# Sharing the masked key-block builds between VectorE and GpSimd, and interleaving mask transposes with weight transposes in the second setup block

A Trainium2 kernel in raw Bass, reviewed for correctness before it was run.

## The reference

~~~python
import numpy as np
import jax
import jax.numpy as jnp
def _softmax(x, axis=-1):
    return jax.nn.softmax(x, axis=axis)
def _gelu(x):
    return jax.nn.gelu(x, approximate=True)
def _silu(x):
    return jax.nn.silu(x)
def _sigmoid(x):
    return jax.nn.sigmoid(x)
def _layernorm(x, axis=-1, eps=1e-05):
    m = jnp.mean(x, axis=axis, keepdims=True)
    v = jnp.var(x, axis=axis, keepdims=True)
    return (x - m) / jnp.sqrt(v + eps)
def _scatter_add(tgt, idx, src, axis=0):
    return tgt.at[idx].add(src)
def _segment_sum(src, seg, n):
    return jax.ops.segment_sum(src, seg, n)
kernel_name = 'mk_xattn_ffn_d2_seqx_r4_8f4743'
def setup_inputs(seed: int=0):
    np.random.seed(seed)
    _w = jnp.asarray
    def _rec_inputs():
        import jax
        import jax.numpy as jnp
        _rk = jax.random.key(seed)
        x = -0.0002928 + 1 * jax.random.normal(jax.random.fold_in(_rk, 1), (4, 1024, 256), jnp.float32)
        _lenS = 1024 - jax.random.randint(jax.random.fold_in(_rk, 7), (4,), 0, max(1, 1024 // 4) + 1, jnp.int32)
        _lenS2 = 77 - jax.random.randint(jax.random.fold_in(_rk, 8), (4,), 0, max(1, 77 // 4) + 1, jnp.int32)
        _ctx_1024P = jax.random.normal(jax.random.fold_in(_rk, 11), (4, 16, 256), jnp.float32)
        _ctx_1024c = jax.random.dirichlet(jax.random.fold_in(_rk, 511), 0.3 * jnp.ones((16,), jnp.float32), (4, 77))
        _ctx_1024t = jnp.einsum('bsk,bkd->bsd', _ctx_1024c, _ctx_1024P)
        _ctx_1024t = _ctx_1024t * jax.lax.rsqrt(jnp.mean(jnp.square(_ctx_1024t)) + 1e-12) * 0.953939
        ctx_1024 = 4.13588e-05 + 0.999923 * (_ctx_1024t + 0.3 * jax.random.normal(jax.random.fold_in(_rk, 611), (4, 77, 256), jnp.float32))
        _validS = jnp.arange(1024)[None, :] < _lenS[:, None]
        _validS2 = jnp.arange(77)[None, :] < _lenS2[:, None]
        _causal = jnp.tril(jnp.ones((1024, 1024), dtype=bool))
        mask_BxSxS2_ik0 = jnp.where(jnp.broadcast_to(_validS2[:, None, :], (4, 1024, 77)), 0, 1).astype(jnp.int32)
        return (x, ctx_1024, mask_BxSxS2_ik0)
    x, ctx_1024, mask_BxSxS2_ik0 = _rec_inputs()
    def _L0_xattn_setup():
        import jax, jax.numpy as jnp
        import numpy as np
        HIDDEN = 256
        NUM_HEADS = 16
        HEAD_DIM = HIDDEN // NUM_HEADS
        SCALE = 1.0 / float(np.sqrt(HEAD_DIM))
        key = jax.random.key(seed)
        ks = jax.random.split(key, 10)
        B, SQ, SKV = (2, 512, 1024)
        init = 0.02
        return {'query_states': jax.random.normal(ks[0], (B, SQ, HIDDEN), dtype=jnp.float32), 'key_value_states': jax.random.normal(ks[1], (B, SKV, HIDDEN), dtype=jnp.float32), 'Wq': jax.random.normal(ks[2], (HIDDEN, HIDDEN), dtype=jnp.float32) * init, 'bq': jnp.zeros((HIDDEN,), dtype=jnp.float32), 'Wk': jax.random.normal(ks[3], (HIDDEN, HIDDEN), dtype=jnp.float32) * init, 'bk': jnp.zeros((HIDDEN,), dtype=jnp.float32), 'Wv': jax.random.normal(ks[4], (HIDDEN, HIDDEN), dtype=jnp.float32) * init, 'bv': jnp.zeros((HIDDEN,), dtype=jnp.float32), 'Wo': jax.random.normal(ks[5], (HIDDEN, HIDDEN), dtype=jnp.float32) * init, 'bo': jnp.zeros((HIDDEN,), dtype=jnp.float32)}
    _L0_xattn_all = _L0_xattn_setup()
    _L0_xattn_in = {k: v for k, v in _L0_xattn_all.items() if k in ('Wq', 'bq', 'Wk', 'bk', 'Wv', 'bv', 'Wo', 'bo')}
    del _L0_xattn_all
    def _L0_ffn_setup():
        import jax, jax.numpy as jnp
        import numpy as np
        B, S, D_MODEL, D_FF = (4, 512, 256, 1024)
        def _quantum_transform(hidden, theta, w_real, w_imag):
            imag = w_imag * jnp.sin(theta + hidden * 0.1)
            quantum_phase = jnp.cos(theta) * w_real + jnp.sin(theta) * w_imag
            return hidden + quantum_phase * imag * 0.1
        key = jax.random.key(seed)
        ks = jax.random.split(key, 8)
        return {'x': jax.random.normal(ks[0], (B, S, D_MODEL), dtype=jnp.float32), 'W1': jax.random.normal(ks[1], (D_MODEL, D_FF), dtype=jnp.float32) * (1.0 / np.sqrt(D_MODEL)), 'b1': jnp.zeros((D_FF,), dtype=jnp.float32), 'quantum_phases': jax.random.normal(ks[2], (D_FF,), dtype=jnp.float32) * (2.0 * np.pi), 'quantum_weights_real': jax.random.normal(ks[3], (D_FF,), dtype=jnp.float32) * 0.1, 'quantum_weights_imag': jax.random.normal(ks[4], (D_FF,), dtype=jnp.float32) * 0.1, 'W2': jax.random.normal(ks[5], (D_FF, D_MODEL), dtype=jnp.float32) * (1.0 / np.sqrt(D_FF)), 'b2': jnp.zeros((D_MODEL,), dtype=jnp.float32)}
    _L0_ffn_all = _L0_ffn_setup()
    _L0_ffn_in = {k: v for k, v in _L0_ffn_all.items() if k in ('W1', 'b1', 'quantum_phases', 'quantum_weights_real', 'quantum_weights_imag', 'W2', 'b2')}
    del _L0_ffn_all
    def _L1_xattn_setup():
        import jax, jax.numpy as jnp
        import numpy as np
        B, NKV, NQ, D, H = (4, 512, 256, 256, 16)
        HD = D // H
        key = jax.random.key(seed)
        ks = jax.random.split(key, 9)
        s = 0.02
        return {'x': jax.random.normal(ks[0], (B, NKV, D), jnp.float32), 'y': jax.random.normal(ks[1], (B, NQ, D), jnp.float32), 'mask': jax.random.randint(ks[2], (B, NQ, NKV), 0, 2, jnp.int32), 'W_kv': jax.random.normal(ks[3], (D, 2 * D), jnp.float32) * s, 'b_kv': jnp.zeros((2 * D,), jnp.float32), 'W_q': jax.random.normal(ks[4], (D, D), jnp.float32) * s, 'b_q': jnp.zeros((D,), jnp.float32), 'W_o': jax.random.normal(ks[5], (D, D), jnp.float32) * s, 'b_o': jnp.zeros((D,), jnp.float32)}
    _L1_xattn_all = _L1_xattn_setup()
    _L1_xattn_in = {k: v for k, v in _L1_xattn_all.items() if k in ('W_kv', 'b_kv', 'W_q', 'b_q', 'W_o', 'b_o')}
    del _L1_xattn_all
    def _L1_ffn_setup():
        import jax, jax.numpy as jnp
        import numpy as np
        BLOCK = 16
        _GRID = jnp.array([0.0, 0.5, 1.0, 1.5, 2.0, 3.0, 4.0, 6.0], dtype=jnp.float32)
        _MID = jnp.array([0.25, 0.75, 1.25, 1.75, 2.5, 3.5, 5.0], dtype=jnp.float32)
        def fp4_quant_dequant(x):
            shape = x.shape
            xb = x.reshape(shape[:-1] + (shape[-1] // BLOCK, BLOCK))
            scale = jnp.max(jnp.abs(xb), axis=-1, keepdims=True) / 6.0
            scale = jnp.maximum(scale, jnp.float32(1e-12))
            xn = xb / scale
            idx = jnp.searchsorted(_MID, jnp.abs(xn))
            q = _GRID[idx] * jnp.sign(xn) * scale
            return q.reshape(shape)
        def fp4_linear(x, w):
            xq = fp4_quant_dequant(x)
            wq = fp4_quant_dequant(w)
            return jnp.einsum('bsk,nk->bsn', xq, wq)
        key = jax.random.key(seed)
        k1, k2, k3, k4 = jax.random.split(key, 4)
        H, I = (256, 704)
        x = jax.random.normal(k1, (4, 1024, H), dtype=jnp.float32)
        w_gate = jax.random.normal(k2, (I, H), dtype=jnp.float32) * 0.02
        w_up = jax.random.normal(k3, (I, H), dtype=jnp.float32) * 0.02
        w_down = jax.random.normal(k4, (H, I), dtype=jnp.float32) * 0.02
        return {'x': x, 'w_gate': w_gate, 'w_up': w_up, 'w_down': w_down}
    _L1_ffn_all = _L1_ffn_setup()
    _L1_ffn_in = {k: v for k, v in _L1_ffn_all.items() if k in ('w_gate', 'w_up', 'w_down')}
    del _L1_ffn_all
    return {'x': x, 'ctx_1024': ctx_1024, 'mask_BxSxS2_ik0': mask_BxSxS2_ik0, 'L0_xattn_Wq': _L0_xattn_in['Wq'], 'L0_xattn_bq': _L0_xattn_in['bq'], 'L0_xattn_Wk': _L0_xattn_in['Wk'], 'L0_xattn_bk': _L0_xattn_in['bk'], 'L0_xattn_Wv': _L0_xattn_in['Wv'], 'L0_xattn_bv': _L0_xattn_in['bv'], 'L0_xattn_Wo': _L0_xattn_in['Wo'], 'L0_xattn_bo': _L0_xattn_in['bo'], 'L0_ffn_W1': _L0_ffn_in['W1'], 'L0_ffn_b1': _L0_ffn_in['b1'], 'L0_ffn_quantum_phases': _L0_ffn_in['quantum_phases'], 'L0_ffn_quantum_weights_real': _L0_ffn_in['quantum_weights_real'], 'L0_ffn_quantum_weights_imag': _L0_ffn_in['quantum_weights_imag'], 'L0_ffn_W2': _L0_ffn_in['W2'], 'L0_ffn_b2': _L0_ffn_in['b2'], 'L1_xattn_W_kv': _L1_xattn_in['W_kv'], 'L1_xattn_b_kv': _L1_xattn_in['b_kv'], 'L1_xattn_W_q': _L1_xattn_in['W_q'], 'L1_xattn_b_q': _L1_xattn_in['b_q'], 'L1_xattn_W_o': _L1_xattn_in['W_o'], 'L1_xattn_b_o': _L1_xattn_in['b_o'], 'L1_ffn_w_gate': _L1_ffn_in['w_gate'], 'L1_ffn_w_up': _L1_ffn_in['w_up'], 'L1_ffn_w_down': _L1_ffn_in['w_down']}
def reference(x, ctx_1024, mask_BxSxS2_ik0, L0_xattn_Wq, L0_xattn_bq, L0_xattn_Wk, L0_xattn_bk, L0_xattn_Wv, L0_xattn_bv, L0_xattn_Wo, L0_xattn_bo, L0_ffn_W1, L0_ffn_b1, L0_ffn_quantum_phases, L0_ffn_quantum_weights_real, L0_ffn_quantum_weights_imag, L0_ffn_W2, L0_ffn_b2, L1_xattn_W_kv, L1_xattn_b_kv, L1_xattn_W_q, L1_xattn_b_q, L1_xattn_W_o, L1_xattn_b_o, L1_ffn_w_gate, L1_ffn_w_up, L1_ffn_w_down):
    import jax
    import jax.numpy as jnp
    def _L0_xattn_ref(query_states, key_value_states, Wq, bq, Wk, bk, Wv, bv, Wo, bo):
        import jax, jax.numpy as jnp
        import numpy as np
        HIDDEN = 256
        NUM_HEADS = 16
        HEAD_DIM = HIDDEN // NUM_HEADS
        SCALE = 1.0 / float(np.sqrt(HEAD_DIM))
        B, SQ, _ = query_states.shape
        _, SKV, _ = key_value_states.shape
        q = query_states @ Wq.T + bq
        k = key_value_states @ Wk.T + bk
        v = key_value_states @ Wv.T + bv
        q = q.reshape(B, SQ, NUM_HEADS, HEAD_DIM).transpose(0, 2, 1, 3) * SCALE
        k = k.reshape(B, SKV, NUM_HEADS, HEAD_DIM).transpose(0, 2, 1, 3)
        v = v.reshape(B, SKV, NUM_HEADS, HEAD_DIM).transpose(0, 2, 1, 3)
        scores = jnp.einsum('bhqd,bhkd->bhqk', q, k)
        attn = jax.nn.softmax(scores, axis=-1)
        ctx = jnp.einsum('bhqk,bhkd->bhqd', attn, v)
        ctx = ctx.transpose(0, 2, 1, 3).reshape(B, SQ, HIDDEN)
        return ctx @ Wo.T + bo
    def _L0_ffn_ref(x, W1, b1, quantum_phases, quantum_weights_real, quantum_weights_imag, W2, b2):
        import jax, jax.numpy as jnp
        import numpy as np
        B, S, D_MODEL, D_FF = (4, 512, 256, 1024)
        def _quantum_transform(hidden, theta, w_real, w_imag):
            imag = w_imag * jnp.sin(theta + hidden * 0.1)
            quantum_phase = jnp.cos(theta) * w_real + jnp.sin(theta) * w_imag
            return hidden + quantum_phase * imag * 0.1
        hidden = jnp.einsum('bsd,df->bsf', x, W1) + b1
        q = _quantum_transform(hidden, quantum_phases, quantum_weights_real, quantum_weights_imag)
        act = jax.nn.relu(q)
        return jnp.einsum('bsf,fd->bsd', act, W2) + b2
    def _L1_xattn_ref(x, y, mask, W_kv, b_kv, W_q, b_q, W_o, b_o):
        import jax, jax.numpy as jnp
        import numpy as np
        B, NKV, NQ, D, H = (4, 512, 256, 256, 16)
        HD = D // H
        b, nkv, _ = x.shape
        nq = y.shape[1]
        kv = x @ W_kv + b_kv
        q = y @ W_q + b_q
        kv = kv.reshape(b, nkv, H, 2 * HD).transpose(0, 2, 1, 3)
        q = q.reshape(b, nq, H, HD).transpose(0, 2, 1, 3)
        k, v = (kv[..., :HD], kv[..., HD:])
        scores = jnp.einsum('bhqd,bhkd->bhqk', q, k) / jnp.sqrt(jnp.float32(HD))
        scores = jnp.where(mask[:, None, :, :] == 0, jnp.float32(-1e+20), scores)
        attn = jax.nn.softmax(scores, axis=-1)
        vals = jnp.einsum('bhqk,bhkd->bhqd', attn, v)
        vals = vals.transpose(0, 2, 1, 3).reshape(b, nq, D)
        return vals @ W_o + b_o
    def _L1_ffn_ref(x, w_gate, w_up, w_down):
        import jax, jax.numpy as jnp
        import numpy as np
        BLOCK = 16
        _GRID = jnp.array([0.0, 0.5, 1.0, 1.5, 2.0, 3.0, 4.0, 6.0], dtype=jnp.float32)
        _MID = jnp.array([0.25, 0.75, 1.25, 1.75, 2.5, 3.5, 5.0], dtype=jnp.float32)
        def fp4_quant_dequant(x):
            shape = x.shape
            xb = x.reshape(shape[:-1] + (shape[-1] // BLOCK, BLOCK))
            scale = jnp.max(jnp.abs(xb), axis=-1, keepdims=True) / 6.0
            scale = jnp.maximum(scale, jnp.float32(1e-12))
            xn = xb / scale
            idx = jnp.searchsorted(_MID, jnp.abs(xn))
            q = _GRID[idx] * jnp.sign(xn) * scale
            return q.reshape(shape)
        def fp4_linear(x, w):
            xq = fp4_quant_dequant(x)
            wq = fp4_quant_dequant(w)
            return jnp.einsum('bsk,nk->bsn', xq, wq)
        gate = fp4_linear(x, w_gate)
        y = fp4_linear(x, w_up)
        h = jax.nn.silu(gate) * y
        return fp4_linear(h, w_down)
    x = x + _L0_xattn_ref(_layernorm(x, axis=-1), ctx_1024, L0_xattn_Wq, L0_xattn_bq, L0_xattn_Wk, L0_xattn_bk, L0_xattn_Wv, L0_xattn_bv, L0_xattn_Wo, L0_xattn_bo)
    x = x + _L0_ffn_ref(_layernorm(x, axis=-1), L0_ffn_W1, L0_ffn_b1, L0_ffn_quantum_phases, L0_ffn_quantum_weights_real, L0_ffn_quantum_weights_imag, L0_ffn_W2, L0_ffn_b2)
    x = x + _L1_xattn_ref(ctx_1024, _layernorm(x, axis=-1), mask_BxSxS2_ik0, L1_xattn_W_kv, L1_xattn_b_kv, L1_xattn_W_q, L1_xattn_b_q, L1_xattn_W_o, L1_xattn_b_o)
    x = x + _L1_ffn_ref(_layernorm(x, axis=-1), L1_ffn_w_gate, L1_ffn_w_up, L1_ffn_w_down)
    return x
_drawn_inputs = setup_inputs
def setup_inputs(seed=0):
    import zlib
    import numpy as np
    out = dict(_drawn_inputs(seed))
    spreads = {'L0_xattn_bq': (0.0, 0.8),
     'L0_xattn_bk': (0.0, 2.0),
     'L0_xattn_bv': (0.0, 0.1),
     'L0_xattn_bo': (0.0, 0.1),
     'L0_ffn_b1': (0.0, 0.1),
     'L0_ffn_b2': (0.0, 0.1),
     'L1_xattn_b_kv': (0.0, 0.314),
     'L1_xattn_b_q': (0.0, 2.0),
     'L1_xattn_b_o': (0.0, 0.1)}
    factors = {'L0_xattn_Wq': 8.0,
     'L0_xattn_Wk': 8.0,
     'L0_ffn_quantum_phases': 8.0,
     'L0_ffn_quantum_weights_real': 35.628,
     'L0_ffn_quantum_weights_imag': 8.0,
     'L1_xattn_W_q': 21.365}
    for name, (base, spread) in spreads.items():
        noise = np.random.default_rng([zlib.crc32(name.encode()), seed]).standard_normal(out[name].shape)
        drawn = base * np.exp(spread * noise) if base else spread * noise
        out[name] = jnp.asarray(drawn.astype(out[name].dtype))
    for name, factor in factors.items():
        out[name] = (out[name] * factor).astype(out[name].dtype)
    return out
~~~

## The kernel before

This version passed the check below.

Parts that the change does not touch are left out, as marked.

~~~python
from contextlib import ExitStack
import concourse.bass as bass
from concourse import mybir
P = 128
ALU = mybir.AluOpType
ACT = mybir.ActivationFunctionType
AX = mybir.AxisListType
F32 = mybir.dt.float32
BF16 = mybir.dt.bfloat16
I32 = mybir.dt.int32
F32R = mybir.dt.float32r
B, S, D, KV = 4, 1024, 256, 77
H, HD = 16, 16
FF0, FF1 = 1024, 704
KC = D // P
R = S // P
T = B * R
HK = H * KV
NCH = -(-HK // P)
HKP = NCH * P
CH = [c * P // KV for c in range(NCH)]
NJ = 3
VW = HD + 1
QB = 16
V_SLOTS = [(c, h, max(CH[c], 8 * h), min(CH[c] + NJ, 8 * h + 8)) for c in range(NCH) for h in range(KC)
           if CH[c] < 8 * h + 8 and CH[c] + NJ > 8 * h]
NF1 = -(-FF1 // P)
SCORE_BANKS = [(0, 6), (6, 12), (12, 16)]
EXP_GROUPS = [(0, 4), (4, 8), (8, 10)]
MAGIC = 1.5 * 2.0 ** 23
TWO_PI = 6.283185307179586
PI_IN = 3.1415925
MASKED = -1e20
ATT_FIRST, ATT_LAST, ATT_LOOP_FROM, ATT_LOOP_TO = -3, T + 2, 5, T - 3
GU_COLS = 2 * NF1 * D
W4_COLS = GU_COLS + KC * NF1 * P
W4_PIECES = ATT_LOOP_TO - ATT_LOOP_FROM
PIECE = W4_COLS // W4_PIECES
PB = PIECE // QB
assert PB * QB * W4_PIECES == W4_COLS
C_BQ, C_BK, C_BV, C_B1, C_TH, C_WR, C_WI, C_END = 0, 4, 8, 12, 20, 28, 36, 44
def valid(t, n=T):
    return not isinstance(t, int) or 0 <= t < n
def wait(eng, sem, count):
    if not isinstance(count, int) or count > 0:
        eng.wait_ge(sem, count)
def run_steps(eng, step, first, last, loop_from, loop_to, before_loop=None):
    assert (loop_to - loop_from) % 2 == 0
    for i in range(first, loop_from):
        step(i, i % 2)
    if before_loop:
        before_loop()
    with eng.Fori(0, (loop_to - loop_from) // 2) as pair:
        step(2 * pair + loop_from, loop_from % 2)
# ... lines 55 to 57 left out
def build(nc, x_in, ctx_in, mask_in, att0_in, att1_in, w1_in, w2_in, w4_in, cols_in, rows_in,
          blockmask_in, headmask_in, ident_in, out):
    with ExitStack() as ctx:
        def sb(name, shape, dt=F32):
            return ctx.enter_context(nc.sbuf_tensor(name, shape, dt))
        def sem(name):
            return ctx.enter_context(nc.semaphore(name))
        x = sb("x", [P, T, D])
        ident = sb("ident", [P, P])
        identb = sb("identb", [P, P], BF16)
        keyident = sb("keyident", [KV, 6 * KV], BF16)
        cols = sb("cols", [P, C_END])
# ... lines 70 to 74 left out
        vblk = sb("vblk", [P, B, NCH * NJ * VW])
        mbT = sb("mbT", [KV, T * P], BF16)
        w4 = sb("w4", [P, W4_COLS])
        expo = sb("expo", [P, 2])
# ... lines 79 to 86 left out
        def own(stack, name, shape, dt=F32):
            g[name] = stack.enter_context(nc.sbuf_tensor(name, shape, dt))
# ... lines 89 to 108 left out
class ContextBlocks:
    def __init__(self, nc, sem, g, l, ctx, psK, psVT, psV):
        self.nc, self.g, self.l, self.psK, self.psVT, self.psV = nc, g, l, psK, psVT, psV
        self.k_mm, self.kT_ready, self.vT_mm, self.vT_ready, self.v_mm, self.vblk_done = (
            sem(f"b{l}_{n}") for n in ("k_mm", "kT_ready", "vT_mm", "vT_ready", "v_mm", "vblk_done"))
        self.bias_mm, self.bias_done, self.kT_low, self.wo_high = (
            sem(f"b{l}_{n}") for n in ("bias_mm", "bias_done", "kT_low", "wo_high"))
        self.kT = ctx.enter_context(nc.sbuf_tensor(f"b{l}_kT", [P, KC, B * KV], F32))
        self.kTs = ctx.enter_context(nc.sbuf_tensor(f"b{l}_kTs", [P, 2, KC, B * KV], F32R))
        self.vT = ctx.enter_context(nc.sbuf_tensor(f"b{l}_vT", [P, KC, B, 3 * KV], F32))
    def products(self, pe):
        nc, l, ctxT, wat, cols = self.nc, self.l, self.g["ctxT"], self.g["wat"][self.l], self.g["cols"]
        for ps, c0, done in ((self.psK, D, self.k_mm), (self.psVT, 3 * D, self.vT_mm)):
            for h in range(KC):
                for k in range(KC):
                    mm = nc.tensor.matmul(ps[h][:, 0:B * KV], wat[:, k, c0 + h * P:c0 + (h + 1) * P], ctxT[:, k, :],
                                          start=(k == 0), stop=(k == KC - 1))
                mm.then_inc(done, 1)
        for k in range(KC):
            mm = nc.tensor.matmul(self.psV[1][:, 0:D],
                                  cols[:, C_BV + 2 * l + k:C_BV + 2 * l + k + 1].broadcast_to([P, P]),
                                  wat[:, k, 2 * D:3 * D], start=(k == 0), stop=(k == KC - 1))
        mm.then_inc(self.bias_mm, 1)
    def value_transposes(self, pe):
        pe.wait_ge(self.vT_ready, KC)
        for n, (c, h, _, _) in enumerate(V_SLOTS):
            if n == 1:
                pe.wait_ge(self.bias_done, 1)
# ... lines 137 to 139 left out
            for b in range(B):
                mm = self.nc.tensor.transpose(self.psV[n % 2][:, b * P:(b + 1) * P], self.vT[:, h, b, off:off + P],
                                              self.g["ident"][:])
            mm.then_inc(self.v_mm, 1)
    def copies(self, act):
        nc, bk = self.nc, C_BK + 2 * self.l
        for h in range(KC):
            act.wait_ge(self.k_mm, h + 1)
            for dst in (self.kT[:, h, :], self.kTs[:, 0, h, :]):
                last = nc.scalar.activation(dst, self.psK[h][:, 0:B * KV], ACT.Identity,
                                            bias=self.g["cols"][:, bk + h:bk + h + 1])
            last.then_inc(self.kT_ready, 1)
        for h in range(KC):
            act.wait_ge(self.vT_mm, h + 1)
            self.nc.scalar.copy(self.vT[:, h].rearrange("p b (r k) -> p b r k", r=3),
                                self.psVT[h][:, 0:B * KV].rearrange("p (b k) -> p b k", b=B).unsqueeze(2)
                                .broadcast_to([P, B, 3, KV])).then_inc(self.vT_ready, 1)
        nc.scalar.copy(self.g[f"wo{self.l}"][:, 0], self.g["wat"][self.l][:, :, 2 * D:3 * D]).then_inc(self.wo_high, 1)
    def keys_head_by_head(self, act):
        act.wait_ge(self.kT_low, KC)
        for n in range(8):
            self.nc.scalar.activation(self.g[f"kblk{self.l}"][:, 1, :, 1, n * KV:(n + 1) * KV],
                                      self.kTs[:, 1, 1, :].bitcast(F32).rearrange("p (b k) -> p b k", b=B),
                                      ACT.Copy, scale=self.g["headmask"][:, n:n + 1])
    def keys_of_heads(self, ve, part, b, h):
        ve.tensor_tensor(self.g[f"kblk{self.l}"][:, part, b, h, :].rearrange("p (n k) -> p n k", n=8),
                         self.kTs[:, part, h, b * KV:(b + 1) * KV].bitcast(F32).unsqueeze(1).broadcast_to([P, 8, KV]),
                         self.g["headmask"][:, :].unsqueeze(2).broadcast_to([P, 8, KV]),
                         ALU.mult)
    def on_gpsimd(self, pool):
        pool.wait_ge(self.kT_ready, KC)
        for b in range(B):
            self.keys_of_heads(self.nc.gpsimd, 0, b, 1)
    def low_parts(self, dve):
        nc, l, g = self.nc, self.l, self.g
        for h in range(KC):
            dve.wait_ge(self.kT_ready, h + 1)
            nc.vector.tensor_tensor(self.kTs[:, 1, h, :], self.kT[:, h, :], self.kTs[:, 0, h, :].bitcast(F32),
                                    ALU.subtract).then_inc(self.kT_low, 1)
        dve.wait_ge(self.bias_mm, 1)
        nc.vector.tensor_tensor(g["rows"][:, 2 * l, :], g["rows"][:, 2 * l, :], self.psV[1][:, 0:D],
                                ALU.add).then_inc(self.bias_done, 1)
        dve.wait_ge(self.wo_high, 1)
        nc.vector.tensor_tensor(g[f"wo{l}"][:, 1], g["wat"][l][:, :, 2 * D:3 * D], g[f"wo{l}"][:, 0].bitcast(F32),
                                ALU.subtract)
    def keys_of_batch(self, dve, part, b):
        dve.wait_ge(self.kT_low, 1)
        self.keys_of_heads(self.nc.vector, part, b, 0)
    def values(self, dve):
        nc, l, g = self.nc, self.l, self.g
        vb = g["vblk"][:].rearrange("p b (n w) -> p b n w", w=VW)
        if l == 0:
            nc.vector.tensor_copy(vb[:, :, :, HD:VW],
                                  g["blockmask"][:, :].unsqueeze(1).unsqueeze(3).broadcast_to([P, B, NCH * NJ, 1]))
        for n, (c, h, h0, h1) in enumerate(V_SLOTS):
            dve.wait_ge(self.v_mm, n + 1)
            i0, width, col = c * NJ + h0 - CH[c], h1 - h0, (h0 - 8 * h) * HD
            nc.vector.tensor_tensor(
                vb[:, :, i0:i0 + width, 0:HD],
                self.psV[n % 2][:].rearrange("p (b n) -> p b n", b=B)[:, :, col:col + width * HD]
                .rearrange("p b (n w) -> p b n w", w=HD),
                g["blockmask"][:, i0:i0 + width].unsqueeze(1).unsqueeze(3).broadcast_to([P, B, width, HD]),
                ALU.mult).then_inc(self.vblk_done, 1)
def first_blocks(nc, sem, g):
    x, ident, identb, keyident, cols, wat = (g[n] for n in ("x", "ident", "identb", "keyident", "cols", "wat"))
    expo, coef, thb = g["expo"], g["coef"], g["thb"]
    with ExitStack() as ctx:
        def ps(name, shape, dt=F32):
            return ctx.enter_context(nc.psum_tensor(name, shape, dt))
        ang = ctx.enter_context(nc.sbuf_tensor("ang", [P, 4, 16], F32))
        blocks = ContextBlocks(nc, sem, g, 0, ctx, *([ps(f"{name}{h}", [P, 512]) for h in range(2)]
                                                for name in ("psK", "psVT", "psV")))
        in_const, in_ctx, in_w0, ang_link, ang_ready, sin_ready = (
            sem(n) for n in ("in_const", "in_ctx", "in_w0", "ang_link", "ang_ready", "sin_ready"))
        with nc.Block() as block:
            @block.sync
            def _(sp):
# ... lines 217 to 221 left out
                for b in range(1, B):
                    sp.dma_start(x[:, b * R:(b + 1) * R, :], xv[b]).then_inc(g["in_x"], 16)
                for n, name in enumerate(("w1_in", "w2_in")):
                    sp.dma_start(g["w4"][:, n * KC * FF0:(n + 1) * KC * FF0].rearrange("p (k n) -> p k n",
                                                                                     n=g[name].shape[1]),
                                 g[name].rearrange("(k p) n -> p k n", p=P)).then_inc(g["in_ffn"], 16)
                sp.dma_start(wat[1][:], g["att1_in"].rearrange("(k p) n -> p k n", p=P)).then_inc(g["in_w1"], 16)
            @block.tensor
            def _(pe):
                pe.wait_ge(in_ctx, 16)
                pe.wait_ge(in_const, 16 * 5)
                pe.wait_ge(in_w0, 16)
                blocks.products(pe)
                blocks.value_transposes(pe)
            @block.scalar
            def _(act):
                for dst, src in ((cols, "cols_in"), (g["headmask"], "headmask_in"), (g["rows"], "rows_in"),
                                 (g["blockmask"], "blockmask_in"), (ident, "ident_in")):
                    act.dma_start(dst[:], g[src]).then_inc(in_const, 16)
                act.wait_ge(in_const, 16 * 5)
                act.wait_ge(ang_ready, 1)
                nc.scalar.activation(ang[:, 3, :], ang[:, 2, :], ACT.Sin).then_inc(sin_ready, 1)
                act.wait_ge(in_w0, 16)
                blocks.copies(act)
                blocks.keys_head_by_head(act)
            @block.gpsimd
            def _(pool):
                nc.gpsimd.memset(expo[:, 0:1], -0.5)
                nc.gpsimd.memset(expo[:, 1:2], 1e-5)
                pool.wait_ge(in_const, 16 * 5)
                nc.gpsimd.tensor_copy(identb[:], ident[:])
                nc.gpsimd.tensor_copy(keyident[:].rearrange("p (n k) -> p n k", n=6),
                                      ident[0:KV, 0:KV].unsqueeze(1).broadcast_to([KV, 6, KV]))
                blocks.on_gpsimd(pool)
            @block.vector
            def _(dve):
                linked = [0]
                def link(ins):
                    linked[0] += 1
                    ins.then_inc(ang_link, 1)
                    dve.wait_ge(ang_link, linked[0])
                def less_turns(a, k, parts):
                    link(nc.vector.tensor_scalar(k, a, 1.0 / TWO_PI, MAGIC, ALU.mult, ALU.add))
                    link(nc.vector.tensor_scalar(k, k, MAGIC, None, ALU.subtract))
                    for part in parts:
                        link(nc.vector.scalar_tensor_tensor(a, k, -part, a, ALU.mult, ALU.add))
                dve.wait_ge(in_const, 16 * 5)
                sn, cs = ang[:, 0, 0:8], ang[:, 0, 8:16]
                link(nc.vector.tensor_copy(sn, cols[:, C_TH:C_TH + 8]))
                less_turns(sn, ang[:, 1, 0:8], (6.28125, TWO_PI - 6.28125))
                link(nc.vector.scalar_tensor_tensor(thb[:], cols[:, C_B1:C_B1 + 8], 0.1, sn, ALU.mult, ALU.add))
                link(nc.vector.tensor_scalar(cs, sn, TWO_PI / 4, None, ALU.add))
                less_turns(cs, ang[:, 1, 8:16], (TWO_PI,))
                nc.vector.tensor_scalar(ang[:, 2, :], ang[:, 0, :], PI_IN, -PI_IN, ALU.min,
                                        ALU.max).then_inc(ang_ready, 1)
                dve.wait_ge(sin_ready, 1)
                link(nc.vector.tensor_tensor(cs, ang[:, 3, 8:16], cols[:, C_WR:C_WR + 8], ALU.mult))
                link(nc.vector.tensor_tensor(sn, ang[:, 3, 0:8], cols[:, C_WI:C_WI + 8], ALU.mult))
                link(nc.vector.tensor_tensor(sn, sn, cs, ALU.add))
                link(nc.vector.scalar_tensor_tensor(coef[:], sn, 0.1, cols[:, C_WI:C_WI + 8], ALU.mult, ALU.mult))
                link(nc.vector.tensor_scalar(thb[:], thb[:], 1.0 / TWO_PI, None, ALU.mult))
                blocks.low_parts(dve)
                for n in range(2 * B):
                    blocks.keys_of_batch(dve, n // B, n % B)
                blocks.values(dve)
def w_high_parts(nc, act, g, n):
    src, high, _ = w_quarter(g, n)
    act.wait_ge(g["in_ffn"], 32)
    nc.scalar.copy(high, src).then_inc(g["w_high"], 1)
def w_low_parts(nc, dve, g, n):
    src, high, low = w_quarter(g, n)
    dve.wait_ge(g["w_high"], n + 1)
    nc.vector.tensor_tensor(low, src, high.bitcast(F32), ALU.subtract).then_inc(g["w_split"], 1)
def w_quarter(g, n):
    width = KC * FF0 // 2
    dst, half = g[("w1", "w2")[n // 2]], n % 2
    parts = [dst[:, part].rearrange("p k n -> p (k n)")[:, half * width:(half + 1) * width] for part in range(2)]
    return g["w4"][:, n * width:(n + 1) * width], parts[0], parts[1]
def w4_piece(g, n):
    return g["w4"][:, bass.ds(n * PIECE, PIECE)]
def by_block(ap):
    return ap.rearrange("p (b q) -> p b q", q=QB)
def w4_scales(nc, dve, g, n, u, part):
    sc, inv, neg = (g["w4scale"][:, u, e, :] for e in range(3))
    if part == 0:
        nc.vector.tensor_reduce(sc, by_block(w4_piece(g, n)), AX.X, ALU.max, apply_absolute_value=True
                                ).then_inc(g["w4_max"], 1)
    elif part == 1:
        dve.wait_ge(g["w4_max"], n + 1)
        nc.vector.tensor_scalar(sc, sc, 1.0 / 6.0, 1e-12, ALU.mult, ALU.max).then_inc(g["w4_scale"], 1)
    elif part == 2:
        dve.wait_ge(g["w4_scale"], n + 1)
        nc.vector.reciprocal(inv, sc).then_inc(g["w4_inv"], 1)
        nc.vector.tensor_scalar(neg, sc, -1.0, None, ALU.mult)
    else:
        dve.wait_ge(g["w4_inv"], n + 1)
        nc.vector.tensor_scalar(inv, inv, 1.0 - 2.0 ** -22, None, ALU.mult).then_inc(g["w4_scaled"], 1)
def w4_scale_up(nc, pool, g, n, u):
    pool.wait_ge(g["w4_scaled"], n + 1)
    piece = by_block(w4_piece(g, n))
    nc.gpsimd.tensor_tensor(by_block(g["w4val"][:, u, :]), piece, g["w4scale"][:, u, 1, :].unsqueeze(2).broadcast_to([P, PB, QB]),
                            ALU.mult).then_inc(g["w4_val"], 1)
def w4_powers(nc, dve, g, n, u):
# ... lines 325 to 330 left out
def w4_rounding(nc, pool, g, n, u):
    val, w, neg = g["w4val"][:, u, :], g["w4pow"][:, u, :], g["w4scale"][:, u, 2, :]
    pool.wait_ge(g["w4_pow"], n + 1)
    nc.gpsimd.tensor_tensor(val, w, val, ALU.add).then_inc(g["w4_sum"], 1)
    pool.wait_ge(g["w4_sum"], n + 1)
    nc.gpsimd.tensor_tensor(val, w, val, ALU.subtract).then_inc(g["w4_round"], 1)
    pool.wait_ge(g["w4_round"], n + 1)
    piece = by_block(g["w4"][:, bass.ds((n + 1) * PIECE - PIECE, PIECE)])
    nc.gpsimd.tensor_tensor(piece, by_block(val), neg.unsqueeze(2).broadcast_to([P, PB, QB]), ALU.mult)
def second_blocks(nc, sem, g):
    ident, identb, mbT, w4, wgu, wdT = (g[n] for n in ("ident", "identb", "mbT", "w4", "wgu", "wdT"))
    with ExitStack() as ctx:
        def ps(name, shape, dt=F32):
            return ctx.enter_context(nc.psum_tensor("m_" + name, shape, dt))
        mask = ctx.enter_context(nc.sbuf_tensor("mask", [P, T * KV], I32))
        mb = ctx.enter_context(nc.sbuf_tensor("mb", [P, T * KV], BF16))
        psX = [ps(f"psX{n}", [P, 512]) for n in range(4)]
        psM = [ps(f"psM{n}", [KV, 8 * P], BF16) for n in range(2)]
        blocks = ContextBlocks(nc, sem, g, 1, ctx, psX[0:2], psX[2:4], [ps(f"psV{n}", [P, 512]) for n in range(2)])
        mb_set, mb_mm, mb_done, w_mm, w_copied, w_low = (sem(n) for n in ("mb_set", "mb_mm", "mb_done", "w_mm", "w_copied", "w_low"))
        gu = w4[:, 0:GU_COLS].rearrange("p (m j k) -> p m j k", m=2, j=NF1)
        dn = w4[:, GU_COLS:].rearrange("p (j n) -> p j n", j=KC)
        groups = []
        for m in range(2):
            for k in range(KC):
                for j0 in (0, 3):
                    n = min(3 * P, FF1 - j0 * P)
                    groups.append(([gu[:, m, j, k * P:(k + 1) * P] for j in range(j0, j0 + 3)],
                                   [wgu[:, part, k, m * FF1 + j0 * P:m * FF1 + j0 * P + n] for part in range(2)],
                                   n))
        for c in range(0, NF1, 2):
            groups.append(([dn[:, j, q * P:(q + 1) * P] for q in (c, c + 1) for j in range(KC)],
                           [wdT[:, c:c + 2, :].rearrange("p c n -> p (c n)")], 4 * P))
        assert [len(dst) for _, dst, _ in groups] == [2] * (2 * B) + [1] * (len(groups) - 2 * B)
        with nc.Block() as block:
            @block.sync
            def _(sp):
                for b in range(B):
                    sp.dma_start(mask[:, b * R * KV:(b + 1) * R * KV],
                                 g["mask_in"][b].rearrange("(p r) k -> p (r k)", r=R)).then_inc(g["in_mask"], 16)
            @block.tensor
            def _(pe):
                pe.wait_ge(g["in_w1"], 16)
                blocks.products(pe)
                pe.wait_ge(blocks.kT_ready, KC)
                for n, (srcs, _, _) in enumerate(groups):
                    if n == 2:
                        pe.wait_ge(blocks.vT_ready, KC)
                    if n >= 4:
                        pe.wait_ge(w_copied, n - 3)
                        pe.wait_ge(w_low, min(n - 3, 8))
                    for q, src in enumerate(srcs):
                        mm = nc.tensor.transpose(psX[n % 4][:, q * P:(q + 1) * P], src, ident[:])
                    mm.then_inc(w_mm, 1)
                pe.wait_ge(mb_set, 1)
                for b in range(B):
                    if b >= 2:
                        pe.wait_ge(mb_done, b - 1)
                    for r in range(R):
                        t = b * R + r
                        mm = nc.tensor.transpose(psM[b % 2][:, r * P:(r + 1) * P], mb[:, t * KV:(t + 1) * KV],
                                                 identb[:])
                    mm.then_inc(mb_mm, 1)
                blocks.value_transposes(pe)
            @block.scalar
            def _(act):
                act.wait_ge(g["in_w1"], 16)
                blocks.copies(act)
                for n, (_, dst, cnt) in enumerate(groups):
                    act.wait_ge(w_mm, n + 1)
                    nc.scalar.copy(dst[0], psX[n % 4][:, 0:cnt]).then_inc(w_copied, 1)
                for b in range(B):
                    act.wait_ge(mb_mm, b + 1)
                    nc.scalar.copy(mbT[:, b * R * P:(b + 1) * R * P], psM[b % 2][:]).then_inc(mb_done, 1)
                blocks.keys_head_by_head(act)
            @block.gpsimd
            def _(pool):
                blocks.on_gpsimd(pool)
            @block.vector
            def _(dve):
                blocks.low_parts(dve)
                for n, (_, dst, cnt) in enumerate(groups[:2 * B]):
                    dve.wait_ge(w_copied, n + 1)
                    nc.vector.tensor_tensor(dst[1], psX[n % 4][:, 0:cnt], dst[0].bitcast(F32), ALU.subtract
                                            ).then_inc(w_low, 1)
                    if n == 1:
                        dve.wait_ge(g["in_mask"], 16 * B)
                        nc.vector.tensor_scalar(mb[:], mask[:], 0.0, MASKED, ALU.is_equal, ALU.mult
                                                ).then_inc(mb_set, 1)
                    blocks.keys_of_batch(dve, n // B, n % B)
                blocks.values(dve)
def attention(nc, sem, l, g):
    x, ident, keyident, mbT, cols, rows, expo = (
        g[n] for n in ("x", "ident", "keyident", "mbT", "cols", "rows", "expo"))
    wat, kblk, vblk = g["wat"][l], g[f"kblk{l}"], g["vblk"]
    scale = float(HD) ** -0.5
    ROW = 2 * l
    with ExitStack() as ctx:
        def sb(name, shape, dt=F32):
            return ctx.enter_context(nc.sbuf_tensor(f"a{l}_{name}", shape, dt))
        def ps(name, shape, dt=F32):
            return ctx.enter_context(nc.psum_tensor(f"a{l}_{name}", shape, dt))
        def sm(name):
            return sem(f"a{l}_{name}")
        st = sb("st", [P, 2, 6])
        mv = sb("mv", [P, 2, 2])
        rstd = sb("rstd", [P, 2, 1])
        xhat = sb("xhat", [P, 2, D])
        xTs = sb("xTs", [P, 2, KC * P])
        qTs = sb("qTs", [P, 2, 2, KC, P], F32R)
        mx = sb("mx", [P, 2, H])
        shifted = sb("shifted", [P, 2, HKP])
        prob = sb("prob", [P, 2, HKP])
        rden = sb("rden", [P, 2, H])
        on = sb("on", [P, 2, D])
        oTs = sb("oTs", [P, 2, 2, KC * P], F32R)
        psS = [ps(f"psS{n}", [P, 512]) for n in range(3)]
# ... lines 448 to 458 left out
        FIRST, LAST, LOOP_FROM, LOOP_TO = ATT_FIRST, ATT_LAST, ATT_LOOP_FROM, ATT_LOOP_TO
        assert LOOP_FROM + 2 < R
        def piece_of(i):
            return i - LOOP_FROM if l == 0 and not isinstance(i, int) else None
        def quarter_of(i):
            return i if l == 0 and isinstance(i, int) and 0 <= i < 4 else None
        with nc.Block() as block:
            @block.vector
# ... lines 467 to 554 left out
            if l == 0:
                @block.sync
                def _(sp):
                    sp.wait_ge(g["w_split"], 4)
                    sp.dma_start(g["w4"][:], g["w4_in"]).then_inc(g["in_w4"], 16)
            @block.gpsimd
            def _(pool):
                def step(i, u):
# ... lines 563 to 565 left out
                    if valid(t):
                        v = 1 - u
                        wait(pool, mv_ready, t + 1)
                        nc.gpsimd.tensor_tensor(rstd[:, v, :], mv[:, v, 1:2], expo[:, 1:2], ALU.add).then_inc(ve_set, 1)
                        wait(pool, ve_set, t + 1)
                        nc.gpsimd.tensor_tensor(rstd[:, v, :], rstd[:, v, :], expo[:, 0:1], ALU.pow
                                                ).then_inc(rstd_ready, 1)
                    if valid(t - 1):
                        wait(pool, xhat_ready, t)
                        nc.gpsimd.tensor_tensor(x[:, t - 1, :], x[:, t - 1, :], rows[:, ROW, :], ALU.add
                                                ).then_inc(bias_added, 1)
                    if piece_of(i) is not None:
# ... lines 578 to 580 left out
            def _(act):
                def step(i, u):
                    v = 1 - u
                    if valid(i + 1):
                        t = i + 1
                        wait(act, xT_mm, t + 1)
                        wait(act, q_mm, t - 1)
                        nc.scalar.copy(xTs[:, v, :], psQ[:, 0:KC * P]).then_inc(xT_copied, 1)
                    if valid(i - 2):
                        t = i - 2
                        wait(act, oT_mm, t + 1)
                        wait(act, y_mm, t - 1)
                        nc.scalar.copy(oTs[:, u, 0, :], psY[:, 0:KC * P]).then_inc(oT_high, 1)
                    if quarter_of(i) is not None:
                        w_high_parts(nc, act, g, quarter_of(i))
                    for n, (c0, c1) in enumerate(EXP_GROUPS):
                        t = i - 1
                        if valid(t):
# ... lines 599 to 611 left out
                run_steps(act, step, FIRST, LAST, LOOP_FROM, LOOP_TO)
            @block.tensor
            def _(pe):
                def scores(t, u):
                    wait(pe, q_low, t + 1)
                    for n, (h0, h1) in enumerate(SCORE_BANKS):
                        wait(pe, shifted_ready, 3 * (t - 1) + n + 1)
                        if l:
                            nc.tensor.matmul(psS[n][:, 0:(h1 - h0) * KV], mbT[:, bass.ds(t * P, P)],
                                             keyident[:, 0:(h1 - h0) * KV], start=True, stop=False,
                                             skip_group_check=True)
                        for k in range(KC):
                            a, b = max(h0, 8 * k), min(h1, 8 * k + 8)
                            if a < b:
                                for m, (p, r) in enumerate(((1, 0), (0, 1), (0, 0))):
                                    mm = nc.tensor.matmul(psS[n][:, (a - h0) * KV:(b - h0) * KV], qTs[:, u, p, k, :],
                                                          kblk[:, r, t // R, k, (a - 8 * k) * KV:(b - 8 * k) * KV],
                                                          start=(l == 0 and m == 0), stop=(m == 2),
                                                          skip_group_check=True)
                        mm.then_inc(score_mm, 1)
                def transpose_pair(dst, src, done):
                    for k in range(KC):
                        mm = nc.tensor.transpose(dst[:, k * P:(k + 1) * P], src[:, k * P:(k + 1) * P], ident[:])
                    mm.then_inc(done, 1)
                def queries(t, u):
                    if valid(t):
                        wait(pe, xT_copied, t + 1)
                        for h in range(KC):
                            for k in range(KC):
                                mm = nc.tensor.matmul(psQ[:, h * P:(h + 1) * P], wat[:, k, h * P:(h + 1) * P],
                                                      xTs[:, u, k * P:(k + 1) * P],
                                                      start=(k == 0), stop=(k == KC - 1))
                        mm.then_inc(q_mm, 1)
                def step(i, u):
# ... lines 646 to 658 left out
                    if valid(i - 1):
                        t = i - 1
                        for n, (c0, c1) in enumerate(EXP_GROUPS):
                            if n == 0:
                                wait(pe, pad_set, 2)
                                wait(pe, shifted_ready, 3 * t + 3)
                            wait(pe, prob_ready, 3 * t + n - 1)
                            for c in range(c0, c1):
                                mm = nc.tensor.transpose(psT[(3 * v + n) % 2][:, (c - c0) * P:(c - c0 + 1) * P],
                                                         shifted[:, v, c * P:(c + 1) * P], ident[:])
                            mm.then_inc(prob_mm, 1)
                            if n == 0:
                                queries(i + 1, v)
                    else:
                        queries(i + 1, v)
                    if valid(i - 2):
                        t = i - 2
                        wait(pe, oT_low, t + 1)
                        terms = [(k, a, b) for k in range(KC) for a, b in ((1, 0), (0, 1), (0, 0))]
                        for m, (k, a, b) in enumerate(terms):
                            mm = nc.tensor.matmul(psY[:, 0:D], oTs[:, u, a, k * P:(k + 1) * P], wo[:, b, k, :],
                                                  start=(m == 0), stop=(m == len(terms) - 1))
                        mm.then_inc(y_mm, 1)
                    if valid(i - 1):
                        t = i - 1
                        wait(pe, on_ready, t)
                        for c in range(NCH):
                            for n, (c0, _) in enumerate(EXP_GROUPS):
                                if c == c0:
                                    wait(pe, prob_ready, 3 * t + n + 1)
                            n = min(NJ, H - CH[c])
                            mm = nc.tensor.matmul(psO[:, CH[c] * VW:(CH[c] + n) * VW], prob[:, v, c * P:(c + 1) * P],
                                                  vblk[:, t // R, c * NJ * VW:(c * NJ + n) * VW],
                                                  start=(c == 0), stop=(c == NCH - 1), skip_group_check=True)
                        mm.then_inc(pv_mm, 1)
                run_steps(pe, step, FIRST, LAST, LOOP_FROM, LOOP_TO)
def ffn_sine(nc, sem, g):
    x, ident, cols, rows, expo = (g[n] for n in ("x", "ident", "cols", "rows", "expo"))
    w1, w2, coef, thb = g["w1"], g["w2"], g["coef"], g["thb"]
    G = 4
    NG = T // G
    NF = FF0 // P
    N = G * P
    AHEAD = 3
    with ExitStack() as ctx:
        def sb(name, shape, dt=F32):
            return ctx.enter_context(nc.sbuf_tensor(f"s_{name}", shape, dt))
        def ps(name, shape, dt=F32):
            return ctx.enter_context(nc.psum_tensor(f"s_{name}", shape, dt))
# ... lines 708 to 729 left out
        FIRST, LAST, LOOP_FROM, LOOP_TO = -2, NG + 1, 2, NG - 2
        def at(s, f):
            return s + f // NF, f % NF
        with nc.Block() as block:
# ... lines 734 to 786 left out
            def _(pool):
                def step(s, u):
                    for f in range(NF):
# ... lines 790 to 795 left out
                        if q >= 0 and valid(s + 2, NG):
                            t = (s + 2) * G + q
                            wait(pool, mv_ready, t + 1)
                            nc.gpsimd.tensor_tensor(rstd[:, q, :], mv[:, q, 1:2], expo[:, 1:2], ALU.add).then_inc(ve_set, 1)
                            wait(pool, ve_set, t + 1)
                            nc.gpsimd.tensor_tensor(rstd[:, q, :], rstd[:, q, :], expo[:, 0:1], ALU.pow
# ... lines 802 to 842 left out
            def _(pe):
                PARTS = ((1, 0), (0, 1), (0, 0))
# ... lines 845 to 878 left out
def ffn_fp4(nc, sem, g):
    x, ident, expo, wgu, wdT, out = (g[n] for n in ("x", "ident", "expo", "wgu", "wdT", "out"))
    NX, NH = D // QB, FF1 // QB
    HALF = FF1 // 2
    OUT_TILES = 4
    with ExitStack() as ctx:
        def sb(name, shape, dt=F32):
            return ctx.enter_context(nc.sbuf_tensor(f"f_{name}", shape, dt))
        def ps(name, shape, dt=F32):
            return ctx.enter_context(nc.psum_tensor(f"f_{name}", shape, dt))
# ... lines 889 to 912 left out
        HT = [(0, 3), (3, 6)]
# ... lines 914 to 918 left out
        FIRST, LAST, LOOP_FROM, LOOP_TO = -5, T + 3, 5, T - 5
        def blocks(ap):
            return ap.rearrange("p (b q) -> p b q", q=QB)
        def spread(ap, n):
            return ap.unsqueeze(2).broadcast_to([P, n, QB])
        with nc.Block() as block:
            @block.vector
            def _(dve):
                def largest(k, src, t, u):
                    q = quant[k]
                    wait(dve, q["res_ready"], t - 1)
# ... lines 930 to 1014 left out
            def _(pool):
                def scale_up(k, src, t, u):
                    q = quant[k]
                    wait(pool, q["scaled_ready"], t + 1)
# ... lines 1019 to 1031 left out
                def step(i, u):
                    v = 1 - u
                    if valid(i + 2):
                        q = quant["x"]
                        a, w = q["val"][:, u, :], q["pow"][:, u, :]
                        wait(pool, q["pow_ready"], i + 3)
                        nc.gpsimd.tensor_tensor(a, w, a, ALU.add).then_inc(q["sum_set"], 1)
                        subtract("x", i + 2, u)
                        scale_down("x", i + 2, u, xT_mm, i + 1)
# ... lines 1041 to 1057 left out
            def _(act):
                def step(i, u):
# ... lines 1060 to 1079 left out
                    if valid(i + 1):
                        t = i + 1
                        wait(act, xT_mm, t + 1)
                        wait(act, gu_mm, 2 * (t - 1))
                        nc.scalar.copy(xTs[:, v, 0, :], psX[:, 0:KC * P]).then_inc(xT_high, 1)
                run_steps(act, step, FIRST, LAST, LOOP_FROM, LOOP_TO)
            @block.tensor
            def _(pe):
                def step(i, u):
                    v = 1 - u
                    def products(m, dst, used):
                        wait(pe, used, i)
                        for h in range(2):
# ... lines 1093 to 1140 left out
def kernel(x, ctx_1024, mask_BxSxS2_ik0, L0_xattn_Wq, L0_xattn_bq, L0_xattn_Wk, L0_xattn_bk, L0_xattn_Wv, L0_xattn_bv,
# ... lines 1142 to 1183 left out
    for name, a in arrays.items():
        a = np.ascontiguousarray(a)
        feeds[f"in_{name}"] = a
        args.append(nc.dram_tensor(f"in_{name}", a.shape, mybir.dt.from_np(a.dtype), kind="ExternalInput").ap())
    args.append(nc.dram_tensor("out_x", (B, S, D), F32, kind="ExternalOutput").ap())
# ... lines 1189 to 1192 left out
~~~

## The change

The change takes load off VectorE during the two setup blocks. A constant `DVE_KEYS = 6` leaves VectorE the first six of its eight masked key-block products and gives the last two (low part, batches 2 and 3, first half of the heads) to GpSimd, which has spare time once its own four are done. In the second setup block, TensorE and ScalarE now walk one shared list, `order`. It puts two mask batches after the eight gate/up weight groups, then the three down-projection groups, then the last two mask batches, so that one kind of work can fill the other's waits.

~~~diff
--- before.py
+++ after.py
@@ -23,8 +23,9 @@
 VW = HD + 1
 QB = 16
 V_SLOTS = [(c, h, max(CH[c], 8 * h), min(CH[c] + NJ, 8 * h + 8)) for c in range(NCH) for h in range(KC)
            if CH[c] < 8 * h + 8 and CH[c] + NJ > 8 * h]
+DVE_KEYS = 6
 NF1 = -(-FF1 // P)
 SCORE_BANKS = [(0, 6), (6, 12), (12, 16)]
 EXP_GROUPS = [(0, 4), (4, 8), (8, 10)]
 MAGIC = 1.5 * 2.0 ** 23
@@ -169,8 +170,11 @@
     def on_gpsimd(self, pool):
         pool.wait_ge(self.kT_ready, KC)
         for b in range(B):
             self.keys_of_heads(self.nc.gpsimd, 0, b, 1)
+        pool.wait_ge(self.kT_low, 1)
+        for n in range(DVE_KEYS, 2 * B):
+            self.keys_of_heads(self.nc.gpsimd, n // B, n % B, 0)
     def low_parts(self, dve):
         nc, l, g = self.nc, self.l, self.g
         for h in range(KC):
             dve.wait_ge(self.kT_ready, h + 1)
@@ -280,10 +284,11 @@
                 link(nc.vector.tensor_tensor(sn, sn, cs, ALU.add))
                 link(nc.vector.scalar_tensor_tensor(coef[:], sn, 0.1, cols[:, C_WI:C_WI + 8], ALU.mult, ALU.mult))
                 link(nc.vector.tensor_scalar(thb[:], thb[:], 1.0 / TWO_PI, None, ALU.mult))
                 blocks.low_parts(dve)
-                for n in range(2 * B):
-                    blocks.keys_of_batch(dve, n // B, n % B)
+                for n in range(DVE_KEYS):
+                    if n < DVE_KEYS:
+                        blocks.keys_of_batch(dve, n // B, n % B)
                 blocks.values(dve)
 def w_high_parts(nc, act, g, n):
     src, high, _ = w_quarter(g, n)
     act.wait_ge(g["in_ffn"], 32)
@@ -360,8 +365,10 @@
                                    n))
         for c in range(0, NF1, 2):
             groups.append(([dn[:, j, q * P:(q + 1) * P] for q in (c, c + 1) for j in range(KC)],
                            [wdT[:, c:c + 2, :].rearrange("p c n -> p (c n)")], 4 * P))
+        order = ([("weights", n) for n in range(2 * B)] + [("mask", 0), ("mask", 1)] +
+                 [("weights", n) for n in range(2 * B, len(groups))] + [("mask", 2), ("mask", 3)])
         assert [len(dst) for _, dst, _ in groups] == [2] * (2 * B) + [1] * (len(groups) - 2 * B)
         with nc.Block() as block:
             @block.sync
             def _(sp):
@@ -372,37 +379,39 @@
             def _(pe):
                 pe.wait_ge(g["in_w1"], 16)
                 blocks.products(pe)
                 pe.wait_ge(blocks.kT_ready, KC)
-                for n, (srcs, _, _) in enumerate(groups):
-                    if n == 2:
-                        pe.wait_ge(blocks.vT_ready, KC)
-                    if n >= 4:
-                        pe.wait_ge(w_copied, n - 3)
-                        pe.wait_ge(w_low, min(n - 3, 8))
-                    for q, src in enumerate(srcs):
-                        mm = nc.tensor.transpose(psX[n % 4][:, q * P:(q + 1) * P], src, ident[:])
-                    mm.then_inc(w_mm, 1)
-                pe.wait_ge(mb_set, 1)
-                for b in range(B):
-                    if b >= 2:
-                        pe.wait_ge(mb_done, b - 1)
-                    for r in range(R):
-                        t = b * R + r
-                        mm = nc.tensor.transpose(psM[b % 2][:, r * P:(r + 1) * P], mb[:, t * KV:(t + 1) * KV],
-                                                 identb[:])
-                    mm.then_inc(mb_mm, 1)
+                for kind, n in order:
+                    if kind == "weights":
+                        if n == 2:
+                            pe.wait_ge(blocks.vT_ready, KC)
+                        if n >= 4:
+                            pe.wait_ge(w_copied, n - 3)
+                            pe.wait_ge(w_low, min(n - 3, 8))
+                        for q, src in enumerate(groups[n][0]):
+                            mm = nc.tensor.transpose(psX[n % 4][:, q * P:(q + 1) * P], src, ident[:])
+                        mm.then_inc(w_mm, 1)
+                    else:
+                        pe.wait_ge(mb_set, 1)
+                        if n >= 2:
+                            pe.wait_ge(mb_done, n - 1)
+                        for r in range(R):
+                            t = n * R + r
+                            mm = nc.tensor.transpose(psM[n % 2][:, r * P:(r + 1) * P], mb[:, t * KV:(t + 1) * KV],
+                                                     identb[:])
+                        mm.then_inc(mb_mm, 1)
                 blocks.value_transposes(pe)
             @block.scalar
             def _(act):
                 act.wait_ge(g["in_w1"], 16)
                 blocks.copies(act)
-                for n, (_, dst, cnt) in enumerate(groups):
-                    act.wait_ge(w_mm, n + 1)
-                    nc.scalar.copy(dst[0], psX[n % 4][:, 0:cnt]).then_inc(w_copied, 1)
-                for b in range(B):
-                    act.wait_ge(mb_mm, b + 1)
-                    nc.scalar.copy(mbT[:, b * R * P:(b + 1) * R * P], psM[b % 2][:]).then_inc(mb_done, 1)
+                for kind, n in order:
+                    if kind == "weights":
+                        act.wait_ge(w_mm, n + 1)
+                        nc.scalar.copy(groups[n][1][0], psX[n % 4][:, 0:groups[n][2]]).then_inc(w_copied, 1)
+                    else:
+                        act.wait_ge(mb_mm, n + 1)
+                        nc.scalar.copy(mbT[:, n * R * P:(n + 1) * R * P], psM[n % 2][:]).then_inc(mb_done, 1)
                 blocks.keys_head_by_head(act)
             @block.gpsimd
             def _(pool):
                 blocks.on_gpsimd(pool)
@@ -416,9 +425,10 @@
                     if n == 1:
                         dve.wait_ge(g["in_mask"], 16 * B)
                         nc.vector.tensor_scalar(mb[:], mask[:], 0.0, MASKED, ALU.is_equal, ALU.mult
                                                 ).then_inc(mb_set, 1)
-                    blocks.keys_of_batch(dve, n // B, n % B)
+                    if n < DVE_KEYS:
+                        blocks.keys_of_batch(dve, n // B, n % B)
                 blocks.values(dve)
 def attention(nc, sem, l, g):
     x, ident, keyident, mbT, cols, rows, expo = (
         g[n] for n in ("x", "ident", "keyident", "mbT", "cols", "rows", "expo"))
~~~

## The check

The check is the build for the chip, then a run in the instruction-level simulator with its race detector on. The run must end, and the outputs must be finite and agree with the reference within bounds. The ways it can end:

A. it passes
B. a data race: two accesses to the same memory (SBUF, PSUM or DRAM) that nothing orders, a PSUM bank conflict among them
C. a semaphore race: a wait that different increments can meet, or an increment or clear that is not ordered with a wait and can change what the wait sees
D. deadlock or hang: instructions wait on each other for ever, whether the build finds the cycle, the simulator stops, or the run times out
E. NaN or inf turns up in an output or on the way
F. wrong values: finite, but they differ from the reference by more than the check allows
G. a read of memory that was never written or still holds another tile's data, or an access out of bounds
H. the build refuses the kernel: no space, an operand or instruction that the hardware rules do not allow, or a check of the builder such as low-precision accumulation
I. the chip stops the program with an error

## The review, before the run

**Coverage of `kblk`.** `keys_of_batch(dve, n // B, n % B)` runs for n = 0..5: part 0 for b = 0..3, then part 1 for b = 0, 1, all with h = 0. GpSimd's added loop covers n = 6, 7: part 1, b = 2, 3, h = 0. GpSimd also keeps part 0, h = 1, and ScalarE writes `[:, 1, :, 1, ...]`. The 16 (part, b, h) cells are each written once. The argument order `n // B, n % B, 0` matches `keys_of_heads(ve, part, b, h)`. Both setup blocks limit VectorE to the same six, so neither layer has a gap or a double write.

**Inputs of the moved products.** They read `kTs[:, 1, 0, ...]`, which VectorE writes in `low_parts` at h = 0 with `.then_inc(self.kT_low, 1)`. GpSimd has `pool.wait_ge(self.kT_low, 1)`. Only VectorE increments `kT_low`, first for h = 0 and then for h = 1, so a count of 1 means h = 0 is finished. VectorE may still be writing `kTs[:, 1, 1, :]`, a disjoint range. `headmask` is covered in the first block by GpSimd's `in_const` wait of 80, and it is not rewritten.

**Outputs and lifetime.** The moved products carry no increment, but neither did the earlier GpSimd, VectorE and ScalarE writes of `kblk`. All rely on the end of the Block before TensorE reads them in attention. The same boundary protects `kTs` until its stack closes. The GpSimd instructions have no dependence on one another's output, so the eight cores need no extra wait.

**Dtypes.** GpSimd already made this `tensor_tensor` form for part 0, from a bitcast fp32 source into the same tensor. The mask product gives the same values on either engine.

**Deadlock in the first block.** Nothing waits on GpSimd's key work. `kT_low` needs `kT_ready`, which needs TensorE and ScalarE. There is no cycle.

**The new order, with numbers.** There are 8 gate/up groups and 3 down groups, so `order` is W0–W7, M0, M1, W8–W10, M2, M3. TensorE and ScalarE walk the same list, and `w_mm`, `w_copied`, `mb_mm` and `mb_done` each have one incrementing engine in index order.

- M0 waits for `mb_set`, which VectorE raises after its n = 1 step. That step needs `w_copied` 2 and the mask DMAs (64). ScalarE reaches W0–W7 before any mask copy, so nothing behind M0 is needed.
- W8, W9 and W10 wait for `w_copied` 5, 6, 7 and `w_low` 5, 6, 7. All come from groups before M0 in ScalarE's list, and VectorE's loop never waits on a mask copy.
- M2 and M3 wait for `mb_done` 1 and 2, which are the copies of M0 and M1. ScalarE does those before W8.
- M0 and M1 need no buffer wait because they are the first uses of `psM[0]` and `psM[1]`.

**PSUM banks.** `psX` takes four, `psM` two of 1024 bf16 (2 KiB each) and `psV` two, eight in all. Group n takes over `psX[n % 4]` after both the ScalarE copy and, for groups with a low part, the VectorE subtraction of group n-4. The overlay on `psK` and `psVT` is still guarded by `kT_ready` and by `vT_ready` at n == 2. ScalarE and VectorE never share a bank: VectorE waits for `w_copied` n+1, and the bank's next group waits for `w_low`.

**Other reads.** `mb` is written once, before `mb_set`. `mbT` slices use n as the batch, as before. `value_transposes` and `values` keep their mutual order after both lists. No allocation or semaphore is added.

**Least trusted place.** The cross-engine read of `kTs[:, 1, 0]` on GpSimd is the one truly new dependency. The `kT_low` wait closes it.

Chances: A 94%, B 2%, C 1%, D 1%, E 0.3%, F 0.7%, G 0.4%, H 0.4%, I 0.2%.

Forecast: A

## The result

The version passed the check.

## Which parts matter

Each of these was run through the same check:

- the change without its part at lines 173 to 173 (from `def low_parts(self, dve):`) of the kernel before: read memory that it had not written, or went out of bounds ("RuntimeError: Attempt to read data for sbuf tensor kblk0 (id: 28) accessed memory that's uninitialized")
- the change without its part at lines 376 to 393 (from `for n, (srcs, _, _) in enumerate(groups):`) of the kernel before: passed the check
- the change without its part at lines 399 to 420 (from `for n, (_, dst, cnt) in enumerate(groups):`) of the kernel before: failed with a data race ("RaceCondition: Single-core race (core 0) / WRITE(kblk1) without proper synchronization with prior op WRITE(kblk1) which is Pool instruction #372, but this WRITE is only synchronized with Pool instructions through #367. / Prior Instruction I-5056 :  PL TensorTensor wait:S[b1_kT_low]>=1 out=[dt.float32r@kblk1_set+7392:[[9856, 128], [1, 616]]] in=[dt.float32@b1_kTs_set+770:[[1232, 128], [0, 8], [1, 77]], dt.float32@headmask_set:[[8, 128], [1, 8], [0, 77]]] op=AluOpType.mult ")

## Why

**Every cell of `kblk` has one writer.** The tensor holds part, batch and head-half, 2 x 4 x 2 = 16 cells per layer. In both setup blocks VectorE's key products stop at n = 5. GpSimd runs `for n in range(DVE_KEYS, 2 * B):` for n = 6 and 7, which are part 1, batches 2 and 3, h = 0. Its earlier loop keeps part 0, h = 1, and ScalarE keeps part 1, h = 1.

Two runs show how tight this split is. Without the GpSimd loop, the check stops on memory of `kblk0` that is "uninitialized", because VectorE's range had already been cut to six. Without the part at lines 399 to 420, VectorE builds all eight cells of the second block again, and the check reports a race between two writes of `kblk1`.

The offsets in that message fit the count. A row of `kblk1` is 9856 elements, part 1 starts at 4928, a batch takes 1232, and 7392 = 4928 + 2 x 1232 is part 1, batch 2, h = 0. The input offset 770 = 616 + 2 x 77 is the low part of `kTs` for the same batch and half. The prior write is therefore GpSimd's n = 6 product, and VectorE's second copy of it has no wait on GpSimd. Equal bytes written twice are still a race here.

**The new cross-engine read.** GpSimd reads `kTs[:, 1, 0]`, which VectorE writes in `low_parts`. The line `pool.wait_ge(self.kT_low, 1)` orders the two. Only VectorE raises `kT_low`, for h = 0 first, so a count of 1 names the right write. The existing `kT_ready` wait alone would not cover it, because that semaphore belongs to ScalarE's copies. Dropping only the `kT_low` wait was not run.

**The end of the products.** The moved products raise no semaphore. TensorE first reads `kblk` in a later Block, so the Block boundary orders them, as it did for the older writers.

**The new order.** Every wait in the list depends on work placed earlier:
- W8 to W10 wait for `w_copied` and `w_low` counts of 5 to 7.
- M2 and M3 wait for `mb_done` counts of 1 and 2.
- M0 waits for `mb_set`, which VectorE raises in its n = 1 step after `w_copied` reaches 2.

The run that gives TensorE its old loop, with ScalarE on the new order, passed. So the two engines need not walk the same list here. The indexed waits and the four `psX` and two `psM` banks leave enough slack for TensorE to do W8 to W10 while ScalarE is still at M0.

That slack has a limit. Suppose `("mask", 0)` stood ahead of group 1 in `order`. TensorE would wait for `mb_set` at M0, with the transposes of W1 after it in its own code. VectorE would wait for `w_copied` 2 before raising `mb_set`, and ScalarE, on the same list, would wait for `mb_mm` 1 at M0, ahead of its copy of W1. That would be a deadlock; not run.

**What is not settled.** The part at lines 399 to 420 holds both ScalarE's loop and VectorE's limit, and its run ended on the double write. It says nothing about ScalarE's old order against TensorE's new one. By reading, that pairing also runs through, since TensorE issues W8 to W10 before M2. The VectorE limit in the first block was not removed on its own.

## On a chip

No chip run is shown. The skill page on SBUF says that a VectorE instruction with two SBUF inputs and a GpSimd instruction that reads SBUF contend for a shared port, and that the later one blocks; this concerns time and not values, so the pass leaves open whether moving two products to GpSimd saves anything.

## The review in hindsight

The forecast was right. The deciding steps were the count of the 16 cells, "each written once", and the check that `kT_low` at 1 means the h = 0 write is finished. The runs bear out the first from both sides: dropping GpSimd's share gives an uninitialised read, and restoring VectorE's share in the second block gives a double write.

One piece of the review carries less than it seems to. It opens the ordering argument with "TensorE and ScalarE walk the same list", but the run with TensorE's old loop passed, so a shared list is not needed to avoid a deadlock here. The waits that follow it, `mb_set`, `w_copied` and `w_low` 5 to 7, and `mb_done` 1 and 2, are the real reason, and they would have shown that this mixed order also runs through.

## What to carry to other kernels

When part of a loop moves to another engine, list every output cell and its writer: a cell left out, never written before and later read is an uninitialised read, and a cell kept by both with nothing to order the two writes is a race even if both write the same values. Check each place that calls the shared helper, since one helper may serve several blocks. When two engines' work is reordered, judge each wait by the count it needs and where that count is produced; matching orders are not always required.
